# A change to a kernel

A Trainium2 kernel in Tile for eight cores. Each change is traced through the code before it is run; then its result is given, and at the end why.

## The inputs

From the reference program:

~~~python
kernel_name = 'mk_decoder_preln_d1_seqx_r8_404d3a'
~~~

The reference program's inputs, by name, type and shape, before any split over the cores:

~~~text
x: bfloat16 [4, 256, 256]
ctx_2048: bfloat16 [4, 256, 256]
L0_attn_w_qkv: bfloat16 [768, 256]
L0_attn_w_o: bfloat16 [256, 256]
L0_ffn_w1: bfloat16 [1024, 256]
L0_ffn_b1: bfloat16 [1024]
L0_ffn_w2: bfloat16 [256, 1024]
L0_ffn_b2: bfloat16 [256]
~~~

## The kernel

This version passes the check below. Lines that stand in the diff are not repeated here, as marked.

~~~python
import numpy as np
import ml_dtypes
from concourse import mybir
import concourse.bass as bass
from concourse.libnrt import PhysicalAddress, get_dma_mask_from_physical, logical_to_physical_core_id
A = mybir.AluOpType
F = mybir.ActivationFunctionType
# ... lines 8 to 16 stand in the diff
        "ctx_2048": (("core_a", "core_b"), None, None),
    }
def kernel(tc, ins, outs):
    nc = tc.nc
    V, S, T, G, SP = nc.vector, nc.scalar, nc.tensor, nc.gpsimd, nc.sync
    x, ctx = ins["x"], ins["ctx_2048"]
# ... lines 23 to 262 stand in the diff
                if rank == 0:
                    total = 0
# ... lines 265 to 281 stand in the diff
~~~

## The check

Each version is built for the chip and then run in the instruction-level simulator with its race detector on. The run must end, and the outputs must be finite and agree with the reference within bounds. A version can fail by a data race, a semaphore race, a deadlock, NaN or inf, wrong values, a read of memory that it has not written, or a refusal by the build. The simulator fills memory that was never written with NaN and refuses most reads of bytes that still belong to an earlier tile. Tile gives a tile its slot at its first write; tiles of one tag take their slots in the order in which the code first writes them, while other ready work may be reordered; a deadlock over slots is found when the kernel is built.

## Change 1, to the kernel above

~~~diff
--- before.py
+++ after.py
@@ -8,9 +8,13 @@
 X = mybir.AxisListType.X
 f32 = mybir.dt.float32
 bf = mybir.dt.bfloat16
+i32 = mybir.dt.int32
 ET = mybir.EngineType
 MAGIC = 12582912.0
 NEG = -1.0e9
+SC32 = float(1.0 / np.sqrt(np.float32(32.0)))
+RLO, RHI = 1.0e-20, 1.0e25
+SAFE_BITS = int(np.float32(128 * 24).view(np.int32))
 def input_shard_spec():
     return {
         "x": (("core_a", "core_b"), None, None),
@@ -23,240 +27,459 @@
     wqkv, wo = ins["L0_attn_w_qkv"], ins["L0_attn_w_o"]
     w1, b1, w2, b2 = ins["L0_ffn_w1"], ins["L0_ffn_b1"], ins["L0_ffn_w2"], ins["L0_ffn_b2"]
     out = outs[0]
-    ident_d = nc.inline_tensor(np.eye(128, dtype=ml_dtypes.bfloat16), name="ident_d")
+    id_np = np.zeros((128, 160), np.float32)
+    id_np[:, 0:128] = np.eye(128)
+    id_np[np.arange(128), 128 + np.arange(128) % 32] = 1.0
+    id_d = nc.inline_tensor(id_np.astype(ml_dtypes.bfloat16), name="id_d")
+    cn = np.zeros((2, 128, 256), np.float32)
     mb_np = np.zeros((2, 128, 256), np.float32)
     for h in range(2):
         for p in range(128):
-            row = 64 * (p // 32) + 32 * h + p % 32
-            mb_np[h, p, row + 1:] = NEG
+            mb_np[h, p, 64 * (p // 32) + 32 * h + p % 32 + 1:] = NEG
+            for s in range(2):
+                cn[h, p, 128 * s + 64 * s + 32 * h + p % 32 + 1:128 * s + 128] = NEG
+    cn_d = nc.inline_tensor(cn.astype(ml_dtypes.bfloat16), name="cn_d")
     mask_d = nc.inline_tensor(mb_np, name="mask_d")
-    pm_np = np.zeros((128, 2), np.float32)
-    for p in range(128):
-        pm_np[p, (p // 16) % 2] = 1.0
-    pm_d = nc.inline_tensor(pm_np, name="pm_d")
     with (
         tc.tile_pool(name="c", bufs=1) as cp,
         tc.tile_pool(name="w", bufs=2) as wp,
-        tc.tile_pool(name="ps", bufs=4, space=bass.MemoryType.PSUM) as ps,
+        tc.tile_pool(name="pb", bufs=1, space=bass.MemoryType.PSUM) as pb,
         tc.tile_pool(name="pt", bufs=2, space=bass.MemoryType.PSUM) as pt,
-        tc.tile_pool(name="pa", bufs=1, space=bass.MemoryType.PSUM) as pa,
     ):
-        hid = SP.partition_id() % 2
-        hv = V.partition_id() % 2
-        xa = cp.tile([128, 2, 256], bf, name="xa")
-        SP.dma_start(out=xa[:], in_=x[0, :, :].rearrange("(t p) d -> p t d", p=128))
-        wq = cp.tile([128, 6, 256], bf, name="wq")
-        S.dma_start(out=wq[:], in_=wqkv[:, :].rearrange("(t p) d -> p t d", p=128))
-        ident = cp.tile([128, 128], bf, name="ident")
-        SP.dma_start(out=ident[:], in_=ident_d[:, :])
-        pm = cp.tile([128, 2], f32, name="pm")
-        SP.dma_start(out=pm[:], in_=pm_d[:, :])
-        xo = cp.tile([128, 256], bf, name="xo")
-        cx = cp.tile([128, 256], bf, name="cx")
-        for j in range(4):
-            SP.dma_start(out=xo[32 * j:32 * j + 32, :], in_=x[0, bass.ds(hid * 32 + 64 * j, 32), :])
-            SP.dma_start(out=cx[32 * j:32 * j + 32, :], in_=ctx[0, bass.ds(hid * 32 + 64 * j, 32), :])
-        maskb = cp.tile([128, 256], f32, name="maskb")
-        SP.dma_start(out=maskb[:], in_=mask_d[bass.ds(hid, 1), :, :].rearrange("o p k -> (o p) k"))
-        wot = cp.tile([128, 2, 256], bf, name="wot")
-        S.dma_start(out=wot[:], in_=wo[:, :].rearrange("(t p) d -> p t d", p=128))
-        w1t = cp.tile([128, 8, 256], bf, name="w1t")
-        S.dma_start(out=w1t[:], in_=w1[:, :].rearrange("(t p) d -> p t d", p=128))
-        w2t = cp.tile([128, 2, 1024], bf, name="w2t")
-        S.dma_start(out=w2t[:], in_=w2[:, :].rearrange("(t p) d -> p t d", p=128))
-        b1b = cp.tile([128, 1024], bf, name="b1b")
-        SP.dma_start(out=b1b[:], in_=b1[:].unsqueeze(0).broadcast_to((128, 1024)))
-        b2b = cp.tile([128, 256], bf, name="b2b")
-        SP.dma_start(out=b2b[:], in_=b2[:].unsqueeze(0).broadcast_to((128, 256)))
-        ones = cp.tile([128, 128], f32, name="ones")
-        V.memset(ones[:], 1.0)
-        nhalf = cp.tile([128, 1], f32, name="nhalf")
-        V.memset(nhalf[:], -0.5)
-        gath = cp.tile([128, 8, 256], bf, name="gath")
-        G.memset(gath[:], 0.0)
-        def transp(dst3, srcs, evac):
-            n = len(srcs)
-            p = pt.tile([128, 8, 128], bf, tag="pt", name="ptt")
-            for i, s in enumerate(srcs):
-                T.transpose(p[:, i, :], s, ident[:])
-            evac(dst3, p[:, :n, :])
+        def bank(tag, name):
+            return pb.tile([128, 512], f32, tag=tag, name=name)
+        def tbank(tag, name):
+            return pb.tile([128, 8, 128], bf, tag=tag, name=name)
         cpv = lambda d, s: V.tensor_copy(d, s)
         cps = lambda d, s: S.activation(d, s, F.Copy)
         sgn = lambda d, s: S.activation(d, s, F.Sign)
-        wqT = cp.tile([128, 2, 6, 128], bf, name="wqT")
-        for dt in range(2):
-            transp(wqT[:, dt, :, :], [wq[:, t, 128 * dt:128 * dt + 128] for t in range(6)], cpv if dt else cps)
-        woT = cp.tile([128, 2, 2, 128], bf, name="woT")
-        transp(woT[:].rearrange("p a b c -> p (a b) c"),
-               [wot[:, t, 128 * dt:128 * dt + 128] for dt in range(2) for t in range(2)], cpv)
-        w1T = cp.tile([128, 2, 8, 128], bf, name="w1T")
-        for dt in range(2):
-            transp(w1T[:, dt, :, :], [w1t[:, t, 128 * dt:128 * dt + 128] for t in range(8)], sgn)
-        w2T = cp.tile([128, 8, 2, 128], bf, name="w2T")
-        for hh in range(2):
-            transp(w2T[:, 4 * hh:4 * hh + 4, :, :].rearrange("p a b c -> p (a b) c"),
-                   [w2t[:, t, 128 * o:128 * o + 128] for o in range(4 * hh, 4 * hh + 4) for t in range(2)], sgn)
-        cxT = cp.tile([128, 2, 128], bf, name="cxT")
-        transp(cxT[:], [cx[:, 128 * nb:128 * nb + 128] for nb in range(2)], cpv)
-        wsum = cp.tile([128, 2], f32, name="wsum")
-        V.tensor_reduce(wsum[:, 0:1], w1t[:].rearrange("p a b -> p (a b)"), X, A.add, apply_absolute_value=True)
-        V.tensor_reduce(wsum[:, 1:2], w2t[:].rearrange("p a b -> p (a b)"), X, A.add, apply_absolute_value=True)
-        pw = pa.tile([128, 2], f32, tag="pa", name="pw")
-        T.matmul(pw[:], ones[:], wsum[:], start=True, stop=True)
-        wmean = cp.tile([128, 2], f32, name="wmean")
-        V.tensor_scalar(wmean[:], pw[:], 1.0 / (1024 * 256), 1.0 / 127.0, A.mult, A.mult)
-        def rpow(dst, src, eps):
-            t = wp.tile([128, 1], f32, tag="rp", name="rp")
-            V.tensor_scalar(t[:], src, eps, None, A.add)
-            G.tensor_tensor(dst, t[:], nhalf[:], A.pow)
-        def ln(dst, src):
-            st = wp.tile([128, 6], f32, tag="st", name="st")
-            mv = wp.tile([128, 2], f32, tag="mv", name="mv")
-            r = wp.tile([128, 1], f32, tag="r", name="r")
-            V.bn_stats(st[:], src)
-            V.bn_aggr(mv[:], st[:])
-            rpow(r[:], mv[:, 1:2], 1e-5)
-            V.tensor_scalar(dst, src, mv[:, 0:1], r[:], A.subtract, A.mult)
-        xn = cp.tile([128, 2, 256], bf, name="xn")
-        for t in range(2):
-            ln(xn[:, t, :], xa[:, t, :])
-        xnT = cp.tile([128, 2, 256], bf, name="xnT")
-        transp(xnT[:].rearrange("p a (b c) -> p (a b) c", b=2),
-               [xn[:, t, 128 * dt:128 * dt + 128] for dt in range(2) for t in range(2)], cpv)
-        KT = cp.tile([128, 2, 256], bf, name="KT")
-        QTz = cp.tile([128, 2, 2, 128], bf, name="QTz")
-        Vs = cp.tile([128, 2, 256], bf, name="Vs")
-        for et in range(2):
-            pk = ps.tile([128, 512], f32, tag="ps", name="pk")
+        gd = nc.dram_tensor("gd", (4, 256, 256), bf)
+        mine = cp.tile([128, 256], bf, name="mine")
+        with tc.manual_schedule():
+            warm = cp.tile([128, 512], bf, name="warm")
+            V.memset(warm[:], 0.0)
+            nhalf = cp.tile([128, 2], f32, name="nhalf")
+            V.memset(nhalf[:], -0.5)
+            dum = cp.tile([128, 1], f32, name="dum")
+            xa = cp.tile([128, 2, 256], bf, name="xa")
+            SP.dma_start(out=xa[:], in_=x[0, :, :].rearrange("(t p) d -> p t d", p=128))
+            wq = cp.tile([128, 6, 256], bf, name="wq")
+            S.dma_start(out=wq[:, 0:4, :], in_=wqkv[0:512, :].rearrange("(t p) d -> p t d", p=128))
+            idt = cp.tile([128, 160], bf, name="idt")
+            SP.dma_start(out=idt[:], in_=id_d[:, :])
+            S.dma_start(out=wq[:, 4:6, :], in_=wqkv[512:768, :].rearrange("(t p) d -> p t d", p=128))
+            ident = idt[:, 0:128]
+            S.activation(dum[:], nhalf[:, 0:1], F.Exp)
+            hv = V.partition_id() % 2
+            hid = SP.partition_id() % 2
+            cst = cp.tile([128, 256], bf, name="cst")
+            SP.dma_start(out=cst[:], in_=cn_d[bass.ds(hid, 1), :, :].rearrange("o p k -> (o p) k"))
+            xo = cp.tile([128, 256], bf, name="xo")
+            cx = cp.tile([128, 256], bf, name="cx")
+            for t, s in ((xo, x), (cx, ctx)):
+                src = s[0, :, :].rearrange("(j h r) d -> h j r d", h=2, r=32)[bass.ds(hid, 1)]
+                SP.dma_start(out=t[:], in_=src.rearrange("o j r d -> (o j) r d"))
+            wot = cp.tile([128, 2, 256], bf, name="wot")
+            SP.dma_start(out=wot[:], in_=wo[:, :].rearrange("(t p) d -> p t d", p=128))
+            w1t = cp.tile([128, 8, 256], bf, name="w1t")
+            SP.dma_start(out=w1t[:], in_=w1[:, :].rearrange("(t p) d -> p t d", p=128))
+            w2t = cp.tile([128, 2, 1024], bf, name="w2t")
+            SP.dma_start(out=w2t[:], in_=w2[:, :].rearrange("(t p) d -> p t d", p=128))
+            b1r = cp.tile([2, 1024], bf, name="b1r")
+            SP.dma_start(out=b1r[:], in_=b1[:].unsqueeze(0).broadcast_to((2, 1024)))
+            b2b = cp.tile([128, 256], bf, name="b2b")
+            SP.dma_start(out=b2b[:], in_=b2[:].unsqueeze(0).broadcast_to((128, 256)))
+            maskb = cp.tile([128, 256], f32, name="maskb")
+            SP.dma_start(out=maskb[:], in_=mask_d[bass.ds(hid, 1), :, :].rearrange("o p k -> (o p) k"))
+            wqTz = cp.tile([128, 2, 2, 2, 128], bf, name="wqTz")
+            V.memset(wqTz[:], 0.0)
+            ones = cp.tile([128, 128], f32, name="ones")
+            V.memset(ones[:], 1.0)
+            oneb = cp.tile([128, 1], bf, name="oneb")
+            V.memset(oneb[:], 1.0)
+            Vs = cp.tile([128, 2, 16, 17], bf, name="Vs")
+            V.memset(Vs[:, :, :, 16:17], 1.0)
+            cxT = cp.tile([128, 2, 4, 33], bf, name="cxT")
+            V.memset(cxT[:, :, :, 32:33], 1.0)
+            E2 = cp.tile([128, 4, 2, 2, 128], bf, name="E2")
+            V.memset(E2[:, :, :, :, 0:64], 0.0)
+            pw0 = bank("mm", "pw0")
+            for i in range(7):
+                T.matmul(pw0[:], warm[:, 0:128], warm[:], start=True, stop=True)
+            st1 = cp.tile([128, 2, 6], f32, name="st1")
+            mv1 = cp.tile([128, 2, 2], f32, name="mv1")
+            rr = cp.tile([128, 2], f32, name="rr1")
+            for t in range(2):
+                V.bn_stats(st1[:, t, :], xa[:, t, :])
+                V.bn_aggr(mv1[:, t, :], st1[:, t, :])
+            def rsq(dst, var, eps):
+                n = dst.shape[1]
+                ve = wp.tile([128, 2], f32, tag="ve", name="ve")
+                V.tensor_scalar(ve[:, 0:n], var, eps, None, A.add)
+                G.tensor_tensor(dst, ve[:, 0:n], nhalf[:, 0:n], A.pow)
+            rsq(rr[:], mv1[:, :, 1], 1e-5)
+            wqT = cp.tile([128, 2, 4, 128], bf, name="wqT")
+            pkq = pt.tile([128, 8, 128], bf, tag="pt", name="pkq")
+            for i in (2, 3, 0, 1):
+                for dt in range(2):
+                    T.transpose(pkq[:, 4 * dt + i, :], wq[:, i, 128 * dt:128 * dt + 128], ident)
+            pkq4 = pkq[:].rearrange("p (d e) c -> p d e c", d=2)
+            cps(wqT[:, :, 0:2, :], pkq4[:, :, 2:4, :])
+            for par in range(2):
+                V.tensor_copy(wqTz[:, :, par, :, :].rearrange("p d e (a b c) -> p d (e a) b c", b=2, c=16)[:, :, :, par, :],
+                              pkq4[:, :, 0:2, :].rearrange("p d e (a b c) -> p d (e a) b c", b=2, c=16)[:, :, :, par, :])
+            xn = cp.tile([128, 2, 256], bf, name="xn")
+            for t in range(2):
+                V.tensor_scalar(xn[:, t, :], xa[:, t, :], mv1[:, t, 0:1], rr[:, t:t + 1], A.subtract, A.mult)
+            pvw = pt.tile([128, 8, 128], bf, tag="pt", name="pvw")
+            for i in range(2):
+                for dt in range(2):
+                    T.transpose(pvw[:, 2 * dt + i, :], wq[:, 4 + i, 128 * dt:128 * dt + 128], ident)
+            cps(wqT[:, :, 2:4, :], pvw[:, 0:4, :].rearrange("p (d e) c -> p d e c", d=2))
+            pxn = tbank("s3", "pxn")
+            for t in range(2):
+                for dt in range(2):
+                    T.transpose(pxn[:, 2 * dt + t, :], xn[:, t, 128 * dt:128 * dt + 128], ident)
+            xnT = cp.tile([128, 2, 256], bf, name="xnT")
+            xnTo = cp.tile([128, 2, 128], bf, name="xnTo")
+            V.tensor_copy(xnT[:].rearrange("p a b -> p (a b)"), pxn[:, 0:4, :].rearrange("p a b -> p (a b)"))
+            V.tensor_copy(xnTo[:].rearrange("p a (o j r) -> p (a j) o r", o=1, r=32),
+                          pxn[:, 0:4, :].rearrange("p a (j t r) -> p (a j) t r", t=2, r=32)[:, :, bass.ds(hv, 1), :])
+            KT = cp.tile([128, 2, 256], bf, name="KT")
+            QTz = cp.tile([128, 2, 2, 128], bf, name="QTz")
+            pk, pq, pv = bank("s0", "pk"), bank("s1", "pq"), bank("s2", "pv")
+            for et in range(2):
+                for dt in range(2):
+                    T.matmul(pk[:, 256 * et:256 * et + 256], wqT[:, dt, et, :], xnT[:, dt, :], start=dt == 0, stop=dt == 1)
+                cps(KT[:, et, :], pk[:, 256 * et:256 * et + 256])
+            for et in range(2):
+                for par in range(2):
+                    c0 = 256 * et + 128 * par
+                    for dt in range(2):
+                        T.matmul(pq[:, c0:c0 + 128], wqTz[:, dt, par, et, :], xnTo[:, dt, :], start=dt == 0, stop=dt == 1)
+                cpv(QTz[:, et, :, :].rearrange("p a b -> p (a b)"), pq[:, 256 * et:256 * et + 256])
+            E1 = cp.tile([128, 4, 2, 2, 128], bf, name="E1")
+            i32b = idt[:, 128:160].unsqueeze(1).broadcast_to((128, 4, 32))
+            def scores1(p):
+                r0 = 32 * p
+                sc = bank("s%d" % p, "sc1")
+                for et in range(2):
+                    T.matmul(sc[:, 256 * et:256 * et + 256], KT[r0:r0 + 32, et, 0:128],
+                             QTz[r0:r0 + 32, et, :, :].rearrange("p a b -> p (a b)"), start=et == 0, stop=False)
+                for s in range(2):
+                    T.matmul(sc[:].rearrange("p (h j r) -> p h j r", h=4, r=32)[:, :, s, :],
+                             cst[r0:r0 + 32, 128 * s:128 * s + 128], i32b[r0:r0 + 32], start=False, stop=s == 1)
+                return sc
+            def exps1(p, sc):
+                S.activation(E1[:, p, :, :, :].rearrange("p a b c -> p (a b c)"), sc[:], F.Exp, scale=0.25)
+            def scores2(p):
+                r0 = 32 * p
+                sc = bank("s%d" % p, "sc2")
+                for et in range(2):
+                    T.matmul(sc[:, 128 * et:128 * et + 128], KT[r0:r0 + 32, et, 128:256],
+                             QTz[r0:r0 + 32, et, :, 64:128], start=et == 0, stop=False)
+                for s in range(2):
+                    T.matmul(sc[:, 0:256].rearrange("p (h j r) -> p h j r", h=4, r=32)[:, :, s, :],
+                             cst[r0:r0 + 32, 128 * s:128 * s + 128], i32b[r0:r0 + 32], start=False, stop=s == 1)
+                return sc
+            def exps2(p, sc):
+                S.activation(E2[:, p, :, :, 64:128].rearrange("p a b c -> p (a b) c"),
+                             sc[:, 0:256].rearrange("p (a c) -> p a c", c=64), F.Exp, scale=0.25)
+            pav = bank("mm", "pav")
+            av = pav[:, 0:272].rearrange("p (h d) -> p h d", d=17)
+            def avs(p):
+                for et in range(2):
+                    for par in range(2):
+                        h = et * 8 + p * 2 + par
+                        T.matmul(av[:, h, :], E1[:, p, et, par, :], Vs[:, 0, h, :], start=True, stop=False)
+                        T.matmul(av[:, h, :], E2[:, p, et, par, :], Vs[:, 1, h, :], start=False, stop=True)
+            sc = scores1(3)
+            exps1(3, sc)
+            sc = scores1(0)
+            exps1(0, sc)
+            for kt in range(2):
+                for dt in range(2):
+                    T.matmul(pv[:, 256 * kt:256 * kt + 256], xnT[:, dt, 128 * kt:128 * kt + 128],
+                             wqT[:, dt, 2:4, :].rearrange("p a b -> p (a b)"), start=dt == 0, stop=dt == 1)
+            for kt in range(2):
+                V.tensor_copy(Vs[:, kt, :, 0:16], pv[:, 256 * kt:256 * kt + 256].rearrange("p (h d) -> p h d", h=16))
+            sc = scores1(1)
+            exps1(1, sc)
+            sc = scores2(3)
+            exps2(3, sc)
+            sc = scores2(0)
+            exps2(0, sc)
+            avs(3)
+            sc = scores2(1)
+            exps2(1, sc)
+            avs(0)
+            sc = scores1(2)
+            exps1(2, sc)
+            po = bank("po", "po")
+            T.matmul(po[:, 0:256], ident, xo[:], start=True, stop=False)
+            woT = cp.tile([128, 2, 2, 128], bf, name="woT")
+            pwo = pt.tile([128, 8, 128], bf, tag="pt", name="pwo")
             for dt in range(2):
-                T.matmul(pk[:, 0:256], wqT[:, dt, 2 + et, :], xnT[:, dt, :], start=dt == 0, stop=dt == 1)
-            S.activation(KT[:, et, :], pk[:, 0:256], F.Copy)
-            pq = ps.tile([128, 512], f32, tag="ps", name="pq")
+                for t in range(2):
+                    T.transpose(pwo[:, 2 * dt + t, :], wot[:, t, 128 * dt:128 * dt + 128], ident)
+            for nb in range(2):
+                T.transpose(pwo[:, 4 + nb, :], cx[:, 128 * nb:128 * nb + 128], ident)
+            cpv(woT[:].rearrange("p a b c -> p (a b c)"), pwo[:, 0:4, :].rearrange("p a b -> p (a b)"))
+            cpv(cxT[:, :, :, 0:32], pwo[:, 4:6, :].rearrange("p n (g c) -> p n g c", g=4))
+            wsum = cp.tile([128, 8], f32, name="wsum")
+            for i in range(4):
+                V.tensor_reduce(wsum[:, i:i + 1], w1t[:, 2 * i:2 * i + 2, :].rearrange("p a b -> p (a b)"), X, A.add,
+                                apply_absolute_value=True)
+            avs(1)
+            sc = scores2(2)
+            exps2(2, sc)
+            w1T = cp.tile([128, 2, 8, 128], bf, name="w1T")
+            pw1 = []
             for dt in range(2):
-                T.matmul(pq[:, 0:256], wqT[:, dt, et, :], xnT[:, dt, :], start=dt == 0, stop=dt == 1)
-            own = pq[:, 0:256].rearrange("p (j t r) -> p t j r", t=2, r=32)[:, bass.ds(hv, 1), :, :]
-            for par in range(2):
-                V.tensor_scalar(QTz[:, par, et, :].rearrange("p (o j r) -> p o j r", o=1, j=4), own, pm[:, par:par + 1], None, A.mult)
-            pv = ps.tile([128, 512], f32, tag="ps", name="pv")
+                p = pt.tile([128, 8, 128], bf, tag="pt", name="pw1")
+                for t in range(8):
+                    T.transpose(p[:, t, :], w1t[:, t, 128 * dt:128 * dt + 128], ident)
+                pw1.append(p)
+                if dt == 0:
+                    avs(2)
             for dt in range(2):
-                T.matmul(pv[:, 0:256], xnT[:, dt, 128 * et:128 * et + 128],
-                         wqT[:, dt, 4:6, :].rearrange("p a b -> p (a b)"), start=dt == 0, stop=dt == 1)
-            V.tensor_copy(Vs[:, et, :], pv[:, 0:256])
-        cxa = cp.tile([128, 256], bf, name="cxa")
-        for h in range(16):
-            et, p, par = h // 8, (h % 8) // 2, h % 2
-            r0 = 32 * p
-            sc = ps.tile([128, 512], f32, tag="ps", name="sc")
-            T.matmul(sc[:, 0:256], QTz[r0:r0 + 32, par, et, :], KT[r0:r0 + 32, et, :], start=True, stop=True)
-            sm = wp.tile([128, 256], f32, tag="sm", name="sm")
-            V.scalar_tensor_tensor(sm[:], sc[:, 0:256], 0.25, maskb[:], A.mult, A.add)
-            nm = wp.tile([128, 1], f32, tag="nm", name="nm")
-            V.tensor_reduce(nm[:], sm[:], X, A.max, negate=True)
-            e = wp.tile([128, 256], bf, tag="e", name="e")
-            su = wp.tile([128, 1], f32, tag="su", name="su")
-            S.activation(e[:], sm[:], F.Exp, bias=nm[:], accum_out=su[:])
-            rc = wp.tile([128, 1], f32, tag="rc", name="rc")
-            V.reciprocal(rc[:], su[:])
-            eT = wp.tile([128, 2, 128], bf, tag="eT", name="eT")
-            transp(eT[:], [e[:, 0:128], e[:, 128:256]], cpv)
-            o = ps.tile([128, 512], f32, tag="ps", name="o")
-            for kt in range(2):
-                T.matmul(o[:, 0:16], eT[:, kt, :], Vs[:, kt, 16 * h:16 * h + 16], start=kt == 0, stop=kt == 1)
-            V.tensor_scalar(cxa[:, 16 * h:16 * h + 16], o[:, 0:16], rc[:], None, A.mult)
-        cxaT = cp.tile([128, 2, 128], bf, name="cxaT")
-        transp(cxaT[:], [cxa[:, 0:128], cxa[:, 128:256]], cpv)
-        po = ps.tile([128, 512], f32, tag="ps", name="po")
-        for dt in range(2):
-            T.matmul(po[:, 0:256], cxaT[:, dt, :], woT[:, dt, :, :].rearrange("p a b -> p (a b)"), start=dt == 0, stop=dt == 1)
-        x1 = cp.tile([128, 256], f32, name="x1")
-        V.tensor_tensor(x1[:], po[:, 0:256], xo[:], A.add)
-        z = cp.tile([128, 256], bf, name="z")
-        ln(z[:], x1[:])
-        xr = pa.tile([128, 256], f32, tag="xr", name="xr")
-        sc32 = float(1.0 / np.sqrt(np.float32(32.0)))
-        for g in range(4):
-            r0 = 32 * g
-            for mb in range(2):
-                sc = ps.tile([128, 512], f32, tag="ps", name="sc")
-                T.matmul(sc[:, 0:256], z[r0:r0 + 32, 128 * mb:128 * mb + 128], cx[r0:r0 + 32, :], start=True, stop=True)
+                sgn(w1T[:, dt, :, :], pw1[dt][:])
+            rc = cp.tile([128, 24], f32, name="rc")
+            V.reciprocal(rc[:, 0:16], av[:, :, 16])
+            cxa = cp.tile([128, 256], bf, name="cxa")
+            V.tensor_tensor(cxa[:].rearrange("p (h d) -> p h d", d=16), av[:, :, 0:16],
+                            rc[:, 0:16].unsqueeze(2).broadcast_to((128, 16, 16)), A.mult)
+            cxaT = cp.tile([128, 2, 128], bf, name="cxaT")
+            def oproj(po, stop):
+                for dt in range(2):
+                    T.matmul(po[:, 0:256], cxaT[:, dt, :], woT[:, dt, :, :].rearrange("p a b -> p (a b)"), start=False,
+                             stop=stop and dt == 1)
+            def cxat():
+                p = tbank("s0", "pcx")
+                for dt in range(2):
+                    T.transpose(p[:, dt, :], cxa[:, 128 * dt:128 * dt + 128], ident)
+                cpv(cxaT[:].rearrange("p a b -> p (a b)"), p[:, 0:2, :].rearrange("p a b -> p (a b)"))
+            z = cp.tile([128, 256], bf, name="z")
+            mvz = cp.tile([128, 2], f32, name="mvz")
+            def ln2(po):
+                st = wp.tile([128, 6], f32, tag="st", name="st")
+                r = wp.tile([128, 1], f32, tag="r", name="r")
+                V.bn_stats(st[:], po[:, 0:256])
+                V.bn_aggr(mvz[:], st[:])
+                rsq(r[:], mvz[:, 1:2], 1e-5)
+                V.tensor_scalar(z[:], po[:, 0:256], mvz[:, 0:1], r[:], A.subtract, A.mult)
+            cxat()
+            oproj(po, True)
+            ln2(po)
+            EX = cp.tile([128, 4, 2, 256], bf, name="EX")
+            prx = bank("mm", "prx")
+            rx = prx[:, 0:264].rearrange("p (m g c) -> p m g c", m=2, g=4)
+            scx = []
+            for g in (1, 2, 3, 0):
+                r0 = 32 * g
+                sc = bank("s%d" % g, "scx")
+                for nb in range(2):
+                    T.matmul(sc[:, 256 * nb:256 * nb + 256], cx[r0:r0 + 32, 128 * nb:128 * nb + 128], z[r0:r0 + 32, :],
+                             start=True, stop=True)
+                scx.append((g, sc))
+            px = bank("po", "px")
+            T.matmul(px[:, 0:256], ident, xo[:], start=True, stop=False)
+            oproj(px, False)
+            for g, sc in scx:
+                S.activation(EX[:, g, :, :].rearrange("p a b -> p (a b)"), sc[:], F.Exp, scale=SC32)
+                for mb in range(2):
+                    for nb in range(2):
+                        T.matmul(rx[:, mb, g, :], EX[:, g, nb, 128 * mb:128 * mb + 128], cxT[:, nb, g, :],
+                                 start=nb == 0, stop=nb == 1)
+            S.activation(dum[:], EX[:, 0, 1, 255:256], F.Gelu)
+            for i in range(4):
+                V.tensor_reduce(wsum[:, 4 + i:5 + i], w2t[:, i // 2, 512 * (i % 2):512 * (i % 2) + 512], X, A.add,
+                                apply_absolute_value=True)
+            V.reciprocal(rc[:, 16:24].rearrange("p (m g) -> p m g", m=2), rx[:, :, :, 32])
+            xr = cp.tile([128, 2, 4, 32], bf, name="xr")
+            V.tensor_tensor(xr[:], rx[:, :, :, 0:32],
+                            rc[:, 16:24].rearrange("p (m g) -> p m g", m=2).unsqueeze(3).broadcast_to((128, 2, 4, 32)), A.mult)
+            def xadd(po):
+                for mb in range(2):
+                    T.matmul(po[:, 256:257], xr[:, mb, :, :].rearrange("p g c -> p (g c)"), oneb[:], start=False, stop=False)
+                for mb in range(2):
+                    T.matmul(po[:, 128 * mb:128 * mb + 128], xr[:, mb, :, :].rearrange("p g c -> p (g c)"), ident,
+                             start=False, stop=mb == 1)
+            xadd(px)
+            cl = cp.tile([128, 24], f32, name="cl")
+            eq = cp.tile([128, 24], bf, name="eq")
+            G.tensor_scalar(cl[:], rc[:], RLO, RHI, A.max, A.min)
+            w2T = cp.tile([128, 8, 2, 128], bf, name="w2T")
+            for hh in range(2):
+                p = pt.tile([128, 8, 128], bf, tag="pt", name="pw2")
+                for o in range(4):
+                    for t in range(2):
+                        T.transpose(p[:, 2 * o + t, :], w2t[:, t, 128 * (4 * hh + o):128 * (4 * hh + o) + 128], ident)
+                sgn(w2T[:, 4 * hh:4 * hh + 4, :, :].rearrange("p a b c -> p (a b) c"), p[:])
+            wm2 = cp.tile([128, 8], f32, name="wm2")
+            wmean = cp.tile([128, 2], f32, name="wmean")
+            rvs = []
+            def side():
+                V.tensor_tensor(eq[:], cl[:], rc[:], A.is_equal)
+                pw = bank("s3", "pw")
+                T.matmul(pw[:, 0:8], ones[:], wsum[:], start=True, stop=True)
+                T.matmul(pw[0:1, 8:32], oneb[:], eq[:], start=True, stop=True)
+                V.tensor_reduce(wm2[:, 0:2], pw[:, 0:8].rearrange("p (a b) -> p a b", a=2), X, A.add)
+                V.tensor_scalar(wmean[:], wm2[:, 0:2], 1.0 / (1024 * 256), 1.0 / 127.0, A.mult, A.mult)
+                fl0 = cp.tile([1, 24], f32, name="fl0")
+                fl = cp.tile([1, 1], f32, name="fl")
+                S.activation(fl0[:], pw[0:1, 8:32], F.Copy, accum_out=fl[:])
+                return fl
+            def ffn(po, first):
+                m2 = wp.tile([128, 1], f32, tag="m2", name="m2")
+                V.scalar_tensor_tensor(m2[:], po[:, 256:257], 1.0 / 256, mvz[:, 0:1], A.mult, A.add)
+                xc = wp.tile([128, 256], f32, tag="xc", name="xc")
+                V.tensor_scalar(xc[:], po[:, 0:256], m2[:], None, A.subtract)
+                am = wp.tile([128, 1], f32, tag="am", name="am")
+                V.tensor_reduce(am[:], xc[:], X, A.max, apply_absolute_value=True)
+                m = wp.tile([128, 1], f32, tag="m", name="m")
+                V.tensor_scalar(m[:], am[:], float(1e-5 * 16 * np.sqrt(1e-11)), 1.0 / 127.0, A.max, A.mult)
+                st = wp.tile([128, 6], f32, tag="st", name="st")
+                mv = wp.tile([128, 2], f32, tag="mv", name="mv")
+                r = wp.tile([128, 1], f32, tag="qr", name="qr")
+                V.reciprocal(r[:], m[:])
+                t = wp.tile([128, 256], f32, tag="qt", name="qt")
+                V.tensor_scalar(t[:], xc[:], r[:], MAGIC, A.mult, A.add)
+                xq = wp.tile([128, 256], bf, tag="xq", name="xq")
+                V.tensor_scalar(xq[:], t[:], MAGIC, None, A.subtract)
+                V.bn_stats(st[:], xc[:])
+                V.bn_aggr(mv[:], st[:])
+                v1 = wp.tile([128, 1], f32, tag="v1", name="v1")
+                V.tensor_scalar(v1[:], mv[:, 1:2], 256.0 * (1.0 + 1e-6), 256.0 * 1e-11, A.mult, A.add)
+                g1 = wp.tile([128, 1], f32, tag="g1", name="g1")
+                G.tensor_tensor(g1[:], v1[:], nhalf[:, 0:1], A.pow)
+                p = pt.tile([128, 8, 128], bf, tag="pt", name="pxq")
+                for dt in range(2):
+                    T.transpose(p[:, dt, :], xq[:, 128 * dt:128 * dt + 128], ident)
+                xqT = wp.tile([128, 2, 128], bf, tag="xqT", name="xqT")
+                cpv(xqT[:].rearrange("p a b -> p (a b)"), p[:, 0:2, :].rearrange("p a b -> p (a b)"))
+                fl = side() if first else None
+                a1 = wp.tile([128, 1], f32, tag="a1", name="a1")
+                V.tensor_scalar(a1[:], am[:], g1[:], 1e-5, A.mult, A.max)
+                V.tensor_tensor(a1[:], a1[:], wmean[:, 0:1], A.mult)
+                ia = wp.tile([128, 1], f32, tag="ia", name="ia")
+                V.reciprocal(ia[:], a1[:])
+                hl = wp.tile([128, 2], bf, tag="hl", name="hl")
+                V.tensor_copy(hl[:, 0:1], ia[:])
+                V.tensor_tensor(hl[:, 1:2], ia[:], hl[:, 0:1], A.subtract)
+                hlT = wp.tile([2, 128], bf, tag="hlT", name="hlT")
+                hh = wp.tile([128, 1024], f32, tag="hh", name="hh")
+                hsq = wp.tile([128, 1024], bf, tag="hsq", name="hsq")
+                ssq = wp.tile([128, 1], f32, tag="ssq", name="ssq")
+                ams = wp.tile([128, 4], f32, tag="ams", name="ams")
+                phs = []
+                for c in range(2):
+                    ph = bank("s%d" % c, "ph")
+                    for dt in range(2):
+                        T.matmul(ph[:], xqT[:, dt, :], w1T[:, dt, 4 * c:4 * c + 4, :].rearrange("p a b -> p (a b)"),
+                                 start=dt == 0, stop=False)
+                    if c == 0:
+                        T.transpose(p[0:2, 2, :], hl[:], ident)
+                        cpv(hlT[:], p[0:2, 2, :])
+                    phs.append(ph)
+                for c in range(2):
+                    T.matmul(phs[c][:], hlT[:], b1r[:, 512 * c:512 * c + 512], start=False, stop=True)
+                if first:
+                    rvs.append(nc.values_load(fl[:].bitcast(i32), engines=(ET.PE, ET.Activation, ET.DVE, ET.Pool),
+                                              skip_runtime_bounds_check_because="any bit pattern is only compared with a constant"))
+                for c in range(4):
+                    S.activation(hh[:, 256 * c:256 * c + 256], phs[c // 2][:, 256 * (c % 2):256 * (c % 2) + 256], F.Gelu, scale=a1[:])
+                    V.tensor_reduce(ams[:, c:c + 1], hh[:, 256 * c:256 * c + 256], X, A.max, apply_absolute_value=True)
+                xb = wp.tile([128, 256], f32, tag="xb", name="xb")
+                am2 = wp.tile([128, 1], f32, tag="am2", name="am2")
+                V.tensor_reduce(am2[:], ams[:], X, A.max)
+                m = wp.tile([128, 1], f32, tag="m", name="m")
+                V.tensor_scalar(m[:], am2[:], float(1e-5 * 32 * 1e-3), 1.0 / 127.0, A.max, A.mult)
+                r = wp.tile([128, 1], f32, tag="qr", name="qr")
+                V.reciprocal(r[:], m[:])
+                t = wp.tile([128, 1024], f32, tag="qt2", name="qt2")
+                hq = wp.tile([128, 1024], bf, tag="hq", name="hq")
+                NV = 640
+                V.tensor_scalar(t[:, 0:NV], hh[:, 0:NV], r[:], MAGIC, A.mult, A.add)
+                S.activation(t[:, NV:1024], hh[:, NV:1024], F.Copy, scale=r[:], bias=MAGIC)
+                V.tensor_scalar(hq[:, 0:NV], t[:, 0:NV], MAGIC, None, A.subtract)
+                S.activation(hq[:, NV:1024], t[:, NV:1024], F.Copy, bias=-MAGIC)
+                hqT = wp.tile([128, 8, 128], bf, tag="hqT", name="hqT")
+                p = pt.tile([128, 8, 128], bf, tag="pt", name="phq")
+                py = bank("s2", "py")
+                for i in range(8):
+                    T.transpose(p[:, i, :], hq[:, 128 * i:128 * i + 128], ident)
+                cpv(hqT[:, 0:5, :].rearrange("p a b -> p (a b)"), p[:, 0:5, :].rearrange("p a b -> p (a b)"))
+                cps(hqT[:, 5:8, :].rearrange("p a b -> p (a b)"), p[:, 5:8, :].rearrange("p a b -> p (a b)"))
+                S.activation(hsq[:], hh[:], F.Square, accum_out=ssq[:])
+                for o in range(8):
+                    T.matmul(py[:, 0:256], hqT[:, o, :], w2T[:, o, :, :].rearrange("p a b -> p (a b)"), start=o == 0, stop=o == 7)
+                V.tensor_tensor(xb[:], po[:, 0:256], b2b[:], A.add)
+                g2 = wp.tile([128, 1], f32, tag="g2", name="g2")
+                rsq(g2[:], ssq[:], 1024.0 * 1e-6)
+                a2 = wp.tile([128, 1], f32, tag="a2", name="a2")
+                V.tensor_scalar(a2[:], am2[:], g2[:], 1e-5, A.mult, A.max)
+                V.tensor_tensor(a2[:], a2[:], wmean[:, 1:2], A.mult)
+                V.scalar_tensor_tensor(mine[:], py[:, 0:256], a2[:], xb[:], A.mult, A.add)
+            ffn(px, True)
+        with tc.If(rvs[0] < SAFE_BITS):
+            for h in range(16):
+                et, p, par = h // 8, (h % 8) // 2, h % 2
+                r0 = 32 * p
+                sc = bank("s%d" % p, "sc")
+                T.matmul(sc[:, 0:256], QTz[r0:r0 + 32, et, par, :], KT[r0:r0 + 32, et, :], start=True, stop=True)
+                sm = wp.tile([128, 256], f32, tag="sm", name="sm")
+                V.scalar_tensor_tensor(sm[:], sc[:, 0:256], 0.25, maskb[:], A.mult, A.add)
                 nm = wp.tile([128, 1], f32, tag="nm", name="nm")
-                V.tensor_reduce(nm[:], sc[:, 0:256], X, A.max, negate=True)
-                nms = wp.tile([128, 1], f32, tag="nms", name="nms")
-                V.tensor_scalar(nms[:], nm[:], sc32, None, A.mult)
-                e = wp.tile([128, 256], f32, tag="ef", name="ef")
+                V.tensor_reduce(nm[:], sm[:], X, A.max, negate=True)
+                e = wp.tile([128, 256], bf, tag="e", name="e")
                 su = wp.tile([128, 1], f32, tag="su", name="su")
-                S.activation(e[:], sc[:, 0:256], F.Exp, bias=nms[:], scale=sc32, accum_out=su[:])
-                rc = wp.tile([128, 1], f32, tag="rc", name="rc")
-                V.reciprocal(rc[:], su[:])
-                en = wp.tile([128, 256], bf, tag="en", name="en")
-                V.tensor_scalar(en[:], e[:], rc[:], None, A.mult)
+                S.activation(e[:], sm[:], F.Exp, bias=nm[:], accum_out=su[:])
+                rc1 = wp.tile([128, 1], f32, tag="rc", name="rc1")
+                V.reciprocal(rc1[:], su[:])
                 eT = wp.tile([128, 2, 128], bf, tag="eT", name="eT")
-                transp(eT[:], [en[:, 0:128], en[:, 128:256]], cpv)
-                for nb in range(2):
-                    T.matmul(xr[r0:r0 + 32, 128 * mb:128 * mb + 128], cxT[:, nb, r0:r0 + 32], eT[:, nb, :],
-                             start=nb == 0, stop=nb == 1)
-        x2 = cp.tile([128, 256], f32, name="x2")
-        V.tensor_tensor(x2[:], xr[:], x1[:], A.add)
-        st = wp.tile([128, 6], f32, tag="st", name="st")
-        mv = wp.tile([128, 2], f32, tag="mv", name="mv")
-        V.bn_stats(st[:], x2[:])
-        V.bn_aggr(mv[:], st[:])
-        xc = cp.tile([128, 256], f32, name="xc")
-        V.tensor_scalar(xc[:], x2[:], mv[:, 0:1], None, A.subtract)
-        def quant(dst, src, src_flat, floor, n):
-            am = wp.tile([128, 1], f32, tag="am", name="am")
-            V.tensor_reduce(am[:], src_flat, X, A.max, apply_absolute_value=True)
-            m = wp.tile([128, 1], f32, tag="m", name="m")
-            V.tensor_scalar(m[:], am[:], floor, 1.0 / 127.0, A.max, A.mult)
-            r = wp.tile([128, 1], f32, tag="qr", name="qr")
-            V.reciprocal(r[:], m[:])
-            t = wp.tile([128, n], f32, tag="qt%d" % n, name="qt")
-            V.tensor_scalar(t[:], src, r[:], MAGIC, A.mult, A.add)
-            V.tensor_scalar(dst, t[:], MAGIC, None, A.subtract)
-            return am
-        v1 = wp.tile([128, 1], f32, tag="v1", name="v1")
-        V.tensor_scalar(v1[:], mv[:, 1:2], 256.0 * (1.0 + 1e-6), 256.0 * 1e-11, A.mult, A.add)
-        g1 = wp.tile([128, 1], f32, tag="g1", name="g1")
-        G.tensor_tensor(g1[:], v1[:], nhalf[:], A.pow)
-        xq = cp.tile([128, 256], bf, name="xq")
-        am1 = quant(xq[:], xc[:], xc[:], float(1e-5 * 16 * np.sqrt(1e-11)), 256)
-        a1 = cp.tile([128, 1], f32, name="a1")
-        V.tensor_scalar(a1[:], am1[:], g1[:], 1e-5, A.mult, A.max)
-        V.tensor_tensor(a1[:], a1[:], wmean[:, 0:1], A.mult)
-        xqT = cp.tile([128, 2, 128], bf, name="xqT")
-        transp(xqT[:], [xq[:, 0:128], xq[:, 128:256]], cpv)
-        hpre = cp.tile([128, 1024], f32, name="hpre")
-        hh = cp.tile([128, 1024], f32, name="hh")
-        hsq = cp.tile([128, 512], f32, name="hsq")
-        ssq = cp.tile([128, 2], f32, name="ssq")
-        for c in range(2):
-            ph = ps.tile([128, 512], f32, tag="ps", name="ph")
-            for dt in range(2):
-                T.matmul(ph[:], xqT[:, dt, :], w1T[:, dt, 4 * c:4 * c + 4, :].rearrange("p a b -> p (a b)"),
-                         start=dt == 0, stop=dt == 1)
-            V.scalar_tensor_tensor(hpre[:, 512 * c:512 * c + 512], ph[:], a1[:], b1b[:, 512 * c:512 * c + 512], A.mult, A.add)
-            S.activation(hh[:, 512 * c:512 * c + 512], hpre[:, 512 * c:512 * c + 512], F.Gelu)
-            S.activation(hsq[:], hh[:, 512 * c:512 * c + 512], F.Square, accum_out=ssq[:, c:c + 1])
-        hq = cp.tile([128, 1024], bf, name="hq")
-        am2 = quant(hq[:], hh[:], hh[:], float(1e-5 * 32 * 1e-3), 1024)
-        v2 = wp.tile([128, 1], f32, tag="v2", name="v2")
-        V.tensor_tensor(v2[:], ssq[:, 0:1], ssq[:, 1:2], A.add)
-        V.tensor_scalar(v2[:], v2[:], 1024.0 * 1e-6, None, A.add)
-        g2 = wp.tile([128, 1], f32, tag="g2", name="g2")
-        G.tensor_tensor(g2[:], v2[:], nhalf[:], A.pow)
-        a2 = cp.tile([128, 1], f32, name="a2")
-        V.tensor_scalar(a2[:], am2[:], g2[:], 1e-5, A.mult, A.max)
-        V.tensor_tensor(a2[:], a2[:], wmean[:, 1:2], A.mult)
-        xb = cp.tile([128, 256], f32, name="xb")
-        V.tensor_tensor(xb[:], x2[:], b2b[:], A.add)
-        hqT = cp.tile([128, 8, 128], bf, name="hqT")
-        transp(hqT[:], [hq[:, 128 * i:128 * i + 128] for i in range(8)], cpv)
-        py = ps.tile([128, 512], f32, tag="ps", name="py")
-        for o in range(8):
-            T.matmul(py[:, 0:256], hqT[:, o, :], w2T[:, o, :, :].rearrange("p a b -> p (a b)"), start=o == 0, stop=o == 7)
-        mine = cp.tile([128, 256], bf, name="mine")
-        V.scalar_tensor_tensor(mine[:], py[:, 0:256], a2[:], xb[:], A.mult, A.add)
-        with tc.collective(replica_groups=[list(range(8))], shared_outs=[gath[:]], sems=1) as cc:
+                pe = pt.tile([128, 8, 128], bf, tag="pt", name="pe")
+                for kt in range(2):
+                    T.transpose(pe[:, kt, :], e[:, 128 * kt:128 * kt + 128], ident)
+                cpv(eT[:], pe[:, 0:2, :])
+                o = bank("mm", "o")
+                for kt in range(2):
+                    T.matmul(o[:, 0:16], eT[:, kt, :], Vs[:, kt, h, 0:16], start=kt == 0, stop=kt == 1)
+                V.tensor_scalar(cxa[:, 16 * h:16 * h + 16], o[:, 0:16], rc1[:], None, A.mult)
+            po = bank("po", "pof")
+            T.matmul(po[:, 0:256], ident, xo[:], start=True, stop=False)
+            cxat()
+            oproj(po, True)
+            ln2(po)
+            px = bank("po", "pxf")
+            T.matmul(px[:, 0:256], ident, xo[:], start=True, stop=False)
+            oproj(px, False)
+            for g in range(4):
+                r0 = 32 * g
+                for mb in range(2):
+                    sc = bank("s%d" % g, "sc")
+                    T.matmul(sc[:, 0:256], z[r0:r0 + 32, 128 * mb:128 * mb + 128], cx[r0:r0 + 32, :], start=True, stop=True)
+                    nm = wp.tile([128, 1], f32, tag="nm", name="nm")
+                    V.tensor_reduce(nm[:], sc[:, 0:256], X, A.max, negate=True)
+                    nms = wp.tile([128, 1], f32, tag="nms", name="nms")
+                    V.tensor_scalar(nms[:], nm[:], SC32, None, A.mult)
+                    e = wp.tile([128, 256], bf, tag="e", name="e")
+                    su = wp.tile([128, 1], f32, tag="su", name="su")
+                    S.activation(e[:], sc[:, 0:256], F.Exp, bias=nms[:], scale=SC32, accum_out=su[:])
+                    rc1 = wp.tile([128, 1], f32, tag="rc", name="rc1")
+                    V.reciprocal(rc1[:], su[:])
+                    eT = wp.tile([128, 2, 128], bf, tag="eT", name="eT")
+                    pe = pt.tile([128, 8, 128], bf, tag="pt", name="pe")
+                    for nb in range(2):
+                        T.transpose(pe[:, nb, :], e[:, 128 * nb:128 * nb + 128], ident)
+                    cpv(eT[:], pe[:, 0:2, :])
+                    o = bank("mm", "o")
+                    for nb in range(2):
+                        T.matmul(o[:, 0:32], eT[:, nb, :], cxT[:, nb, g, 0:32], start=nb == 0, stop=nb == 1)
+                    V.tensor_scalar(xr[:, mb, g, :], o[:, 0:32], rc1[:], None, A.mult)
+            xadd(px)
+            ffn(px, False)
+        with tc.collective(replica_groups=[list(range(8))], shared_outs=[gd[:, :, :]], sems=1) as cc:
             (recv,) = cc.sems
             for arm in tc.SwitchCoreId([ET.Pool], n=256):
                 rank = arm.logical % 8
@@ -265,17 +488,16 @@
                     for r in range(1, 8):
                         src = logical_to_physical_core_id(arm.logical + r, arm.node_id_4, trn_type="TRN2")
                         total += bin(get_dma_mask_from_physical(src, int(arm) % 128)).count("1")
-                    G.tensor_copy(gath[:, 0, :], mine[:])
-                    cc.wait_entry_barrier(synchronizes=[gath[:]])
-                    cc.wait_inc(recv, total, acquire=[gath[:]])
+                    cc.wait_entry_barrier(synchronizes=[gd[:, :, :]])
+                    cc.wait_inc(recv, total, acquire=[gd[:, :, :]])
                 else:
                     dst = logical_to_physical_core_id(arm.logical - rank, arm.node_id_4, trn_type="TRN2")
                     pa0 = PhysicalAddress.from_phys(dst, node_id=arm.node_id_4)
                     mask = get_dma_mask_from_physical(int(arm) % 128, dst)
-                    cc.remote_dma(gath[:, rank, :], mine[:], remote_sem=recv, pid=pa0.pnc, routing_id=pa0.rid,
-                                  dma_engine_mask=mask)
-        for r in range(8):
-            b, hb = r // 2, r % 2
-            for j in range(4):
-                eng = SP if (r + j) % 2 else S
-                eng.dma_start(out=out[b, 64 * j + 32 * hb:64 * j + 32 * hb + 32, :], in_=gath[32 * j:32 * j + 32, r, :])
+                    cc.remote_dma(gd[rank // 2, :, :].rearrange("(j h r) d -> h j r d", h=2, r=32)[rank % 2], mine[:], remote_sem=recv,
+                                  pid=pa0.pnc, routing_id=pa0.rid, dma_engine_mask=mask)
+        S.dma_start(out=out[0, :, :].rearrange("(j h r) d -> h j r d", h=2, r=32)[0], in_=mine[:])
+        S.dma_start(out=out[0, :, :].rearrange("(j h r) d -> h j r d", h=2, r=32)[1],
+                    in_=gd[0, :, :].rearrange("(j h r) d -> h j r d", h=2, r=32)[1])
+        SP.dma_start(out=out[1:4, :, :].rearrange("b (p s) d -> (b p) (s d)", s=8),
+                     in_=gd[1:4, :, :].rearrange("b (p s) d -> (b p) (s d)", s=8))
~~~

### Trace

1. Hunks in order.
   - Constants `i32`, `SC32`, `RLO`, `RHI`, `SAFE_BITS` are added.
   - `id_d` and `cn_d` replace `ident_d` and `pm_d`.
   - The PSUM pools become `pb` (bufs=1) and `pt` (bufs=2).
   - The body runs under `tc.manual_schedule()`, computes transposed scores without a max, and has an `If` fallback.
   - `gath` in SBUF becomes `gd` in DRAM, and the output DMAs change.

2. PSUM space. `pb` has tags `mm`, `s0`, `s1`, `s2`, `s3`, `po`, so 6 tiles of 2048 bytes. `pt` has 2. Six plus two is the 8 banks of a partition, with nothing spare and nothing over.

3. Can a fixed order deadlock on a one-slot tag?
   - `s3`: `pxn`, read by the two V copies; `scores1(3)`, read by `exps1`; `scores2(3)`; `scx`; `pw`. Each reader is issued before the next first write.
   - `s0`: `pk` (read by `cps(KT…)`), `sc1`, `sc2`, `pcx`, `scx`, `ph`.
   - `s2`: `pv`, read into `Vs` before `scores1(2)`; later `py`.
   - `mm`: `pw0`, then `pav` (first written in `avs(3)`), then `prx` after the `rc` and `cxa` reads.
   - `po`: `px` is first written after `ln2(po)`.
   - `pt`: `pkq` 0, `pvw` 1, `pwo` 0, `pw1` 1 and 0, where the second needs only the V copies of `pwo`, issued earlier.

   No cycle appears.

4. Written bits in `scores1`. `start=et == 0` clears the whole bank and writes columns 0-255. `et=1` has start False and finds clear bits in 256-511, so it overwrites. The mask matmuls then add. This follows the Trainium skill's PSUM page: the first flag clears bits over the bank, and a later unflagged matmul overwrites where clear. In `avs`, each head finishes its start/stop pair before the next start clears the bits, so no sum is open. `rx` behaves alike. In `px`, column 256 has a clear bit after the start at 0:256; `mb=0` writes it and `mb=1` adds.

5. Causal mask. For key tile 0 and s=0, `cn[h,p,32h+p%32+1:128]` is NEG. For s=1 the start is 128+64+32h+r+1. In `scores1`, j=0,1 receive them; j=2,3 see all of keys 0-127. In `scores2`, queries 64:128 are j=2,3 and keys are 128-255: local limit 64s+32h+r, the same table. `E2[..., 0:64]` is memset to 0 for j=0,1. The rhs `i32b[r0:r0+32]` is an identity in every 32-row block because column 128+p%32 is set.

6. Projections. `pkq` slots 0,1 are Q and 2,3 are K; `wqT[:, :, 0:2]` takes K and 2:4 takes V from `pvw`. `wqTz` has 16-column groups of one parity filled over a zero memset, so `pq` gives Q with the other parity zero, in columns 256et+128par, matching `QTz[:, et, par]`. `xnTo` selects half `hv`: 2 dt × 2 tiles × 2 j makes 8 blocks of 32. The order matches the rows of `xo`.

7. Cross attention. `scx` holds [n, m]; `EX` as lhsT gives `rx[m, mb, g, 0:33]`, with column 32 the sum from the ones memset in `cxT`. `xadd` transposes through `ident` into rows (g c), as the old `xr[r0:r0+32, …]`. The mean `m2` is the mean of x1 plus column 256 over 256. Correct.

8. Does leaving out the max give inf? `z` is normalised over 256 columns and the product runs over 32 rows divided by about 5.66, so exponents should be small for ordinary drawn inputs. `rc` against `RLO`/`RHI` guards the sums: 128·24=3072 equal flags, compared as float bits, and `If(rvs[0] < SAFE_BITS)` recomputes. Positive float bits order like integers.

9. FFN bias. `ph = xq·w1 + (hi+lo)·b1`, with hi+lo close to 1/a1, then Gelu with `scale=a1`. The K=2 matmul uses `hlT` and `b1r`, both starting at partition 0. `wmean` is needed before `a1`; `side()` issues its matmuls earlier, and `wsum[4:8]` is written before `side()`. The transpose into `p[0:2, 2, :]` touches another bank than `ph`, so its bit clearing is harmless.

10. Operand legality. G touches `cl`, `rc`, `nhalf` and the small tiles of its pow calls, all SBUF. V takes one PSUM tensor at most in `cxa`, `xb`, `mine`. Transposes write bf16 into bf16 PSUM tiles of even runs. Matmul widths stay at or under 512. Row tiles in `scores` use a separate bank for each p.

11. Shapes in DMAs. `xo` [128,256] is filled from a [4,32,256] view, and `mine` goes to such a view too. Element counts agree, 32768 each. In `scores2` a [128,128] output meets a [32,2,64] operand, 128 columns each. The Trainium skill does not say whether a builder insists on equal ranks; no printed line refuses them.

12. Fallback. `cxa`, `z`, `mvz`, `xr` and `mine` belong to pools that stay open. PSUM tiles are fresh. The branch has no SP instruction, and `rvs` is loaded on PE, Activation, DVE and Pool.

13. Collective. `G.memset(gath…)` and the copy of `mine` are gone. On rank 0, ranks 2-7 fill `gd[1:4]` and rank 1 fills the odd half of `gd[0]`; the even half is neither written nor read, since `out[0]` half 0 comes from `mine`. `cc.wait_inc(recv, total, acquire=[gd[:, :, :]])` orders the reads after arrival. The seven senders match `range(1, 8)`.

14. Do cores 1 to 7 read `gd` unwritten? Yes: the last DMAs run on every core, and nothing writes `gd` there. It is a raw copy DRAM to DRAM into that core's `out`. In the old code those cores wrote zeros from `gath`, so their `out` never held the answer and only rank 0's could agree with the reference. The copy feeds no computation. The exposure is whether the simulator rejects such a copy; this stays open.

15. Weighing. Slots, bits, masks, layouts and waits hold on paper. The riskiest new access is the unwritten `gd` read on cores 1-7; on rank 0 the `acquire` of `gd` closes it. The secondary doubt is the unequal ranks of step 11. The forecast is a pass, with a read of unwritten memory the likeliest alternative.

Verdict before the run: it passes the check (chance of passing: 66 in 100).

### Result

The version produced NaN or inf.

~~~text
concourse.bass_interp.WorkerFailure: Worker process crashed during simulation: 3 (exit code 1), 5 (exit code 1), 6 (exit code 1), 8 (exit code 1)
Worker 3 raised bass_rust.NonfiniteError: gd has 32768 nan elements, 100%
(The other workers' errors are in this exception's `raised`, and on stderr.)
~~~

## Trying a fix

Step 14 names the fault: 32768 is 4·32·256, exactly the odd half of `gd[0]` read by the second final `S.dma_start`; the `gd[1:4]` copy reads 196608. Every core needs `gd` filled before `wait_entry_barrier`, as `G.memset(gath[:], 0.0)` did; zeros from `warm` supply that.

~~~diff
--- before.py
+++ after.py
@@ -92,4 +92,6 @@
             maskb = cp.tile([128, 256], f32, name="maskb")
             SP.dma_start(out=maskb[:], in_=mask_d[bass.ds(hid, 1), :, :].rearrange("o p k -> (o p) k"))
+            for b in range(4):
+                SP.dma_start(out=gd[b, :, :].rearrange("(p s) d -> p (s d)", s=2), in_=warm[:])
             wqTz = cp.tile([128, 2, 2, 2, 128], bf, name="wqTz")
             V.memset(wqTz[:], 0.0)
~~~

Four copies of 128 by 512 zeros cover all 262144 elements of `gd`, so both final reads are finite on cores 1 to 7. No new tile or PSUM bank is needed. The new risk is on rank 0, where zeros must land before the senders write. A numerical fault or race hidden by the crash remains possible, but a pass is likelier. Chance of passing: 83 in 100.

The patched version passed the check.

The run confirms that zeros in `gd` remove the NaN, and no race or wrong value showed; the patched version was not run on a chip. The patch removes the read of unwritten memory, but rank 0's result on a chip does not depend on it, so it only quiets the check. It adds four DMAs per core, and "Every core needs `gd` filled" is false: rank 0 receives every part of `gd` that it reads. Another place to mend is the tail, whose reads of `gd` could be kept to rank 0; it would leave most of `out` unwritten on the other cores.

## Why change 1 failed

The check's description gives the rule: unwritten memory holds NaN, and NaN fails a version, whether or not the copied value matters. Before the change `G.memset(gath[:], 0.0)`, run on all cores, protected the tail reads. On a chip the two copies from `gd` would only move whatever bytes it holds into the `out` of cores 1 to 7, and rank 0's result is untouched, so only the checker objects.

The trace in hindsight. Step 14 found the place and then left it: "The exposure is whether the simulator rejects such a copy; this stays open." The stated check already says that unwritten memory holds NaN and that NaN or an unwritten read fails a version. Step 13 had noted that `G.memset(gath…)` was gone, but did not ask what that memset did for cores 1 to 7. The two together give the failure before any run, and the forecast should have been a failure, by NaN or by a read of unwritten memory.

The wait of step 13 orders the reads after arrival on rank 0, as that step says. On the other cores no data arrives. There the join pads the count for `recv`, and the reads go through instead of hanging.

The rank doubt of step 11 is no fault: the patched version builds with the same DMA views. The counts of step 2 (eight banks), step 8 (3072 flags) and step 13 (seven senders) hold.

To carry over. When the fill of a buffer is removed, check for every core that each later read finds bytes written on that core, above all where only the root core receives data. An unwritten float DRAM source of a plain DMA, as bf16 `gd` here, fails the simulator by its NaN even if its copy is never used.
